# A change to a kernel

A Trainium2 kernel in Tile for eight cores. Each change is traced through the code before it is run; then its result is given, and at the end why.

## The inputs

From the reference program:

~~~python
kernel_name = 'mk_conv_preact_d2_conv_nchw64_r2_238195'
~~~

The reference program's inputs, by name, type and shape, before any split over the cores:

~~~text
x: bfloat16 [4, 32, 128, 128]
L0_conv_W_in: bfloat16 [255, 32]
L0_conv_W_dw: bfloat16 [85, 1, 3, 3]
L0_conv_fft_weight: bfloat16 [85, 1, 1, 8, 5]
L0_conv_W_out: bfloat16 [32, 85]
L1_conv_W_in: bfloat16 [255, 32]
L1_conv_W_dw: bfloat16 [85, 1, 3, 3]
L1_conv_fft_weight: bfloat16 [85, 1, 1, 8, 5]
L1_conv_W_out: bfloat16 [32, 85]
~~~

## The kernel

This version passes the check below.

~~~python
import numpy as np
import ml_dtypes
import concourse.bass as bass
import concourse.tile as tile
from contextlib import ExitStack
from concourse import mybir
from concourse.libnrt import get_dma_mask_from_physical, logical_to_physical_core_id, PhysicalAddress
BF = mybir.dt.bfloat16
F32 = mybir.dt.float32
U32 = mybir.dt.uint32
AF = mybir.ActivationFunctionType
ALU = mybir.AluOpType
HID, DIM = 85, 32
GN_EPS = 1e-5
def input_shard_spec():
    return {"x": (("core_a", "core_b"), None, "hbm", None)}
def _dft():
    rows, widx = [], []
    hh, ww = np.meshgrid(np.arange(8), np.arange(8), indexing="ij")
    for v in range(5):
        for u in range(8):
            if v in (0, 4):
                if u > 4:
                    continue
                ids = [(u, v)] if u in (0, 4) else [(u, v), (8 - u, v)]
            else:
                ids = [(u, v)]
            ph = 2 * np.pi * (u * hh + v * ww) / 8
            c, s = np.cos(ph), np.sin(ph)
            for b in ((c,) if (v in (0, 4) and u in (0, 4)) else (c, s)):
                rows.append((b / np.linalg.norm(b)).reshape(64))
                widx.append(ids)
    F = np.array(rows)
    assert F.shape == (64, 64) and np.allclose(F @ F.T, np.eye(64))
    S = np.zeros((40, 64))
    for f, ids in enumerate(widx):
        for (u, v) in ids:
            S[u * 5 + v, f] += 1.0 / len(ids)
    return F, S
def _consts():
    F, S = _dft()
    A = np.zeros((8, 2, 8, 2, 64))
    for p in range(2):
        A[:, p, :, p, :] = F.reshape(64, 8, 8).transpose(1, 2, 0)
    A = A.reshape(128, 128)
    cb = np.zeros((128, 512))
    cb[:, 0:128] = np.eye(128)
    cb[:, 128:256] = A
    cb[:, 256:384] = A.T
    cb[0:40, 384:448] = S
    cb[0:40, 448:512] = S
    k = np.arange(128)
    cf = (k[:, None] % 32 == k[None, :] % 32).astype(np.float32) / 16384.0
    return cb.astype(ml_dtypes.bfloat16), cf
def _peer(arm, r):
    me = arm.logical
    phys = logical_to_physical_core_id(me - me % 8 + r, arm.node_id_4)
    pa = PhysicalAddress.from_phys(phys, node_id=arm.node_id_4)
    return dict(pid=pa.pnc, routing_id=pa.rid, dma_engine_mask=get_dma_mask_from_physical(arm.pa.phys, phys))
def _engines(mask):
    return bin(mask).count("1")
def kernel(tc, ins, outs):
    nc = tc.nc
    cb_np, cf_np = _consts()
    cb_d = nc.inline_tensor(cb_np, name="cb")
    cf_d = nc.inline_tensor(cf_np, name="cf")
    x, out = ins["x"], outs[0]
    ET = mybir.EngineType
    GROUPS = [list(range(8))]
    with ExitStack() as es:
        pool = es.enter_context(tc.sbuf_pool(name="c", bufs=1))
        work = es.enter_context(tc.sbuf_pool(name="w", bufs=4))
        psA = es.enter_context(tc.psum_pool(name="pa", bufs=4))
        psB = es.enter_context(tc.psum_pool(name="pb", bufs=4))
        es.enter_context(tc.manual_schedule(engines={ET.PE, ET.Activation, ET.DVE, ET.Pool}))
        XB0 = pool.tile([128, 2, 1024], BF, name="XB0")
        XP = [pool.tile([128, 18, 130], BF, name=f"XP{l}") for l in range(2)]
        XS = [pool.tile([128, 2, 2, 512], BF, name=f"XS{l}") for l in range(2)]
        XH = [pool.tile([128, 2, 2, 4, 128], BF, name=f"XH{l}") for l in range(2)]
        HX = [pool.tile([128, 128], BF, name=f"HX{l}") for l in range(2)]
        st = [pool.tile([128, 2, n], F32, name=f"st{n}") for n in (2, 4)]
        sx = [pool.tile([128, 2, n], F32, name=f"sx{n}") for n in (2, 4)]
        X2 = pool.tile([128, 2048], BF, name="X2")
        obuf = [pool.tile([128, 2, 4, n], BF, name=f"obuf{i}") for i, n in enumerate((1024, 512, 256, 256))]
        cb = pool.tile([128, 512], BF, name="cbs")
        comb = pool.tile([128, 128], F32, name="cfs")
        msk = pool.tile([128, 2], F32, name="msks")
        mhalf = pool.tile([128, 1], F32, name="mhalf")
        for kr in range(2):
            nc.sync.dma_start(out=XB0[:, kr, :], in_=x[0, :, :, :].rearrange("c (j k r) w -> k j c (r w)", j=4, k=2)[kr])
        def load(l, q):
            W_in, W_dw, W_ff, W_out = (ins[f"L{l}_conv_{n}"] for n in ("W_in", "W_dw", "fft_weight", "W_out"))
            win = pool.tile([HID, 3, DIM], BF, name=f"win{l}")
            q.dma_start(out=win[:], in_=W_in[:, :].rearrange("(t o) c -> o t c", t=3))
            wdw = pool.tile([HID, 9], BF, name=f"wdw{l}")
            nc.sync.dma_start(out=wdw[:], in_=W_dw[:, :, :, :].rearrange("o u a b -> o (u a b)"))
            wff = pool.tile([HID, 40], BF, name=f"wff{l}")
            nc.sync.dma_start(out=wff[:], in_=W_ff[:, :, :, :, :].rearrange("o u t a b -> o (u t a b)"))
            wou = pool.tile([DIM, HID], BF, name=f"wou{l}")
            nc.sync.dma_start(out=wou[:], in_=W_out[:, :])
            return win, wdw, wff, wou
        nc.sync.dma_start(out=cb[:], in_=cb_d[:])
        raw0 = load(0, nc.sync)
        one = pool.tile([128, 1], F32, name="one")
        nc.vector.memset(one[:], 0.0)
        nc.scalar.activation(out=one[:], in_=one[:], func=AF.Gelu)
        nc.sync.dma_start(out=comb[:], in_=cf_d[:])
        rows_j = x[0, :, :, :].rearrange("c (j r) w -> r j c w", j=4)
        nc.sync.dma_start(out=XP[0][32:128, 0, 1:129], in_=rows_j[15, 0:3])
        nc.sync.dma_start(out=XP[0][0:96, 17, 1:129], in_=rows_j[0, 1:4])
        raw1 = load(1, nc.sync)
        for l in range(2):
            nc.gpsimd.memset(HX[l][:].bitcast(U32), 0)
        nc.gpsimd.memset(mhalf[:], -0.5)
        I, A, AT, E = cb[:, 0:128], cb[:, 128:256], cb[:, 256:384], cb[0:40, 384:512]
        def bank(a=False):
            return psA.tile([128, 512], F32, name="cv") if a else psB.tile([128, 512], F32, name="b")
        def warm(n):
            pt = bank(True)
            for _ in range(n):
                nc.tensor.matmul(pt[:], I, cb[:], start=True, stop=True)
        def repeat(l, raw):
            rep = pool.tile([HID, 3, 4, DIM], BF, name=f"rep{l}")
            (nc.vector if l else nc.gpsimd).tensor_copy(out=rep[:], in_=raw[0][:].unsqueeze(2).broadcast_to([HID, 3, 4, DIM]))
            return rep
        def diagonal(l, raw):
            dia = pool.tile([HID, 9, HID], BF, name=f"dia{l}")
            for e, t0, t1 in ((nc.gpsimd, 0, 9),) if l else ((nc.gpsimd, 0, 4), (nc.vector, 4, 9)):
                e.tensor_tensor(out=dia[:, t0:t1], in0=I[0:HID, 0:HID].unsqueeze(1).broadcast_to([HID, t1 - t0, HID]),
                                in1=raw[1][:, t0:t1].unsqueeze(2).broadcast_to([HID, t1 - t0, HID]), op=ALU.mult)
            return dia
        def evac(o, i, dve):
            if dve:
                nc.vector.tensor_copy(out=o, in_=i)
            else:
                nc.scalar.activation(out=o, in_=i, func=AF.Copy)
        def weights_a(l, raw, rep):
            _, _, wff, wou = raw
            lt = [rep[:, t].rearrange("o g c -> o (g c)") for t in range(3)]
            r = {}
            pt = bank(True)
            for t in range(2):
                nc.tensor.matmul(pt[:, HID * t:HID * t + HID], lt[1 + t], I[0:HID, 0:HID], start=True, stop=True)
            nc.tensor.matmul(pt[0:HID, 200:200 + DIM], wou[:], I[0:DIM, 0:DIM], start=True, stop=True)
            nc.tensor.matmul(pt[0:40, 240:240 + HID], wff[:], I[0:HID, 0:HID], start=True, stop=True)
            wft = pool.tile([40, HID], BF, name=f"wft{l}")
            nc.vector.tensor_copy(out=wft[:], in_=pt[0:40, 240:240 + HID])
            r["wo"] = pool.tile([HID, DIM], BF, name=f"wo{l}")
            nc.vector.tensor_copy(out=r["wo"][:], in_=pt[0:HID, 200:200 + DIM])
            r["wfg"] = pool.tile([128, 2, HID], F32, name=f"wfg{l}")
            nc.scalar.activation(out=r["wfg"][:], in_=pt[:, 0:2 * HID].rearrange("p (t o) -> p t o", t=2), func=AF.Copy)
            r["dc"] = pool.tile([HID, 1], F32, name=f"dc{l}")
            nc.vector.tensor_copy(out=r["dc"][:], in_=wff[:, 0:1])
            r["wft"] = wft
            return r
        def weights_r(l, r):
            pt = bank(l == 0)
            nc.tensor.matmul(pt[:, 0:HID], E, r["wft"][:], start=True, stop=True)
            r["wr"] = pool.tile([128, HID], F32, name=f"wr{l}")
            nc.vector.tensor_copy(out=r["wr"][:], in_=pt[:, 0:HID])
        def weights_b(l, rep, dia, r):
            r["wc"] = pool.tile([128, 9, HID], F32, name=f"wc{l}")
            for t0, n in ((0, 4), (4, 5)):
                pt = bank(l == 0)
                nc.tensor.matmul(pt[:, 0:n * HID], rep[:, 0].rearrange("o g c -> o (g c)"), dia[:, t0:t0 + n].rearrange("o t k -> o (t k)"),
                                 start=True, stop=True)
                evac(r["wc"][:, t0:t0 + n], pt[:, 0:n * HID].rearrange("p (t o) -> p t o", o=HID), l == 1)
        def exchange(l, edges):
            n = 2 + 2 * l
            with tc.collective(replica_groups=GROUPS, shared_outs=[sx[l][:], HX[l][:]], sems=2, stream=f"pair{l}") as cc:
                for arm in tc.SwitchCoreId([ET.Pool]):
                    rank = arm.logical % 8
                    t = _peer(arm, rank ^ 1)
                    e = _engines(t["dma_engine_mask"])
                    cc.remote_dma(sx[l][:], st[l][:], remote_sem=cc.sems[1], **t)
                    for src, dst in edges(rank % 2):
                        cc.remote_dma(dst, src, remote_sem=cc.sems[0], **t)
                    if l == 0:
                        nc.gpsimd.memset(msk[:, 0:1], float(rank % 2))
                        nc.gpsimd.memset(msk[:, 1:2], float(1 - rank % 2))
                    cc.wait_inc(cc.sems[1], e, acquire=[sx[l][:]])
                    cc.wait_inc(cc.sems[0], len(edges(rank % 2)) * e, acquire=[HX[l][:]])
        def own_stats(l):
            n = 2 + 2 * l
            ps = bank()
            nc.tensor.matmul(ps[:, 0:2 * n], comb[:], st[l][:].rearrange("p a n -> p (a n)"), start=True, stop=False)
            return ps
        def affine(l, w, ps, mid_pe, mid_dve):
            n = 2 + 2 * l
            nc.tensor.matmul(ps[:, 0:2 * n], comb[:], sx[l][:].rearrange("p a n -> p (a n)"), start=False, stop=True)
            mid_pe()
            m = pool.tile([128, 2], F32, name=f"mm{l}")
            nc.vector.tensor_reduce(out=m[:], in_=ps[:, 0:2 * n].rearrange("p (a n) -> p a n", a=2), axis=mybir.AxisListType.X, op=ALU.add)
            v = pool.tile([128, 2], F32, name=f"vv{l}")
            nc.vector.scalar_tensor_tensor(out=v[:, 0:1], in0=m[:, 0:1], scalar=m[:, 0:1], in1=m[:, 1:2], op0=ALU.mult, op1=ALU.subtract, reverse1=True)
            nc.vector.tensor_scalar(out=v[:, 1:2], in0=v[:, 0:1], scalar1=0.0, scalar2=GN_EPS, op0=ALU.max, op1=ALU.add)
            s = pool.tile([128, 1], F32, name=f"sc{l}")
            nc.gpsimd.tensor_tensor(out=s[:], in0=v[:, 1:2], in1=mhalf[:], op=ALU.pow)
            mhl = pool.tile([128, 2], BF, name=f"mhl{l}")
            nc.vector.tensor_scalar(out=mhl[:, 0:1], in0=m[:, 0:1], scalar1=-1.0, scalar2=None, op0=ALU.mult)
            nc.vector.scalar_tensor_tensor(out=mhl[:, 1:2], in0=m[:, 0:1], scalar=-1.0, in1=mhl[:, 0:1], op0=ALU.mult, op1=ALU.subtract)
            mid_dve()
            wg = pool.tile([128, HID], BF, name=f"wge{l}")
            nc.scalar.activation(out=wg[:], in_=w["wfg"][:, 1], func=AF.Copy, scale=s[:])
            wf = pool.tile([128, HID], BF, name=f"wfe{l}")
            nc.vector.tensor_scalar(out=wf[:], in0=w["wfg"][:, 0], scalar1=s[:], scalar2=None, op0=ALU.mult)
            wc = pool.tile([128, 9, HID], BF, name=f"wce{l}")
            nc.scalar.activation(out=wc[:, 0:4], in_=w["wc"][:, 0:4], func=AF.Copy, scale=s[:])
            nc.vector.tensor_scalar(out=wc[:, 4:9], in0=w["wc"][:, 4:9], scalar1=s[:], scalar2=None, op0=ALU.mult)
            mp = pool.tile([128, 2], F32, name=f"mp{l}")
            nc.gpsimd.tensor_tensor(out=mp[:], in0=m[:, 0:1].broadcast_to([128, 2]), in1=msk[:], op=ALU.mult)
            for i, p0, row in ((0, 0, 0), (1, 96, 17)):
                nc.gpsimd.tensor_scalar(out=XP[l][p0:p0 + 32, row, 1:129], in0=HX[l][p0:p0 + 32, :],
                                        scalar1=msk[p0:p0 + 32, i:i + 1], scalar2=mp[p0:p0 + 32, 1 - i:2 - i], op0=ALU.mult, op1=ALU.add)
            nc.gpsimd.tensor_copy(out=XP[l][:, :, 0:130:129], in_=m[:, 0:1].unsqueeze(1).broadcast_to([128, 18, 2]))
            return dict(w, wfe=wf, wge=wg, wce=wc, mhl=mhl, m=m)
        def gate_bias(l, w):
            pb = bank()
            for i in range(2):
                nc.tensor.matmul(pb[0:HID, 0:1], w["wge"][0:32, :], w["mhl"][0:32, i:i + 1], start=(i == 0), stop=(i == 1), tile_position=(0, 0))
            w["bg"] = pool.tile([HID, 1], F32, name=f"bg{l}")
            nc.vector.tensor_copy(out=w["bg"][:], in_=pb[0:HID, 0:1])
        def conv_bias(l, w):
            pb = bank(True)
            nc.tensor.matmul(pb[0:HID, 0:2], w["wfe"][0:32, :], w["mhl"][0:32, :], start=True, stop=True, tile_position=(0, 0))
            for t in range(9):
                nc.tensor.matmul(pb[0:HID, 2:4], w["wce"][0:32, t, :], w["mhl"][0:32, :], start=(t == 0), stop=(t == 8), tile_position=(0, 0))
            pc = pool.tile([HID, 2], F32, name=f"pc{l}")
            nc.vector.tensor_reduce(out=pc[:], in_=pb[0:HID, 0:4].rearrange("p (a b) -> p a b", b=2), axis=mybir.AxisListType.X, op=ALU.add)
            w["bc"] = pool.tile([HID, 1], F32, name=f"bc{l}")
            nc.vector.scalar_tensor_tensor(out=w["bc"][:], in0=pc[:, 0:1], scalar=w["dc"][:], in1=pc[:, 1:2], op0=ALU.mult, op1=ALU.add)
        xts = {}
        def trans_a(l, g, a=False):
            kr, hh = g
            p0 = bank(a)
            for s in range(4):
                nc.tensor.matmul(p0[:, 128 * s:128 * s + 128], XS[l][:, kr, hh, 128 * s:128 * s + 128], I, start=True, stop=True)
            xt = xts[l, g] = work.tile([128, 4, 128], BF, name="xt")
            evac(xt[:].rearrange("p s n -> p (s n)"), p0[:], False)
        def trans_b(l, g, a=False):
            kr, hh = g
            xt = xts[l, g]
            p1 = bank(a)
            for s in range(4):
                nc.tensor.matmul(p1[:, 128 * s:128 * s + 128], xt[:, s, :], A, start=True, stop=True)
            evac(XH[l][:, kr, hh].rearrange("p s n -> p (s n)"), p1[:], False)
        def halves(l, g):
            return l == 1 and g[0] == 1
        def gate_mix(l, w, g, ge, v2, pair):
            a, b = g
            other = [j for j in range(4) if j not in pair]
            pts = [bank() for _ in range(4)]
            for j in pair:
                P = slice(32 * j, 32 * j + 32)
                rhs = XS[l][P, a, b, :] if not halves(l, g) else XS[1][P, a].rearrange("p h (s r w) -> p r (h s) w", s=4, w=16)[:, 4 * b:4 * b + 4]
                o = pts[j][0:HID, :] if not halves(l, g) else pts[j][0:HID, :].rearrange("p (r s w) -> p r s w", r=4, w=16)
                nc.tensor.matmul(o, w["wge"][P, :], rhs, start=True, stop=True, tile_position=(32 * j, 0))
            for s in range(4):
                for j in other:
                    nc.tensor.matmul(pts[j][:, HID * s:HID * s + HID], XH[l][32 * j:32 * j + 32, a, b, s, :], w["wfe"][32 * j:32 * j + 32, :],
                                     start=True, stop=True, tile_position=(32 * j, 0))
            for j in pair:
                nc.scalar.activation(out=ge[:, j, :], in_=pts[j][0:HID, :], func=AF.Gelu, bias=w["bg"][:])
            for j in other:
                nc.vector.tensor_tensor(out=v2[:, j], in0=pts[j][:, 0:4 * HID].rearrange("p (s o) -> p s o", s=4),
                                        in1=w["wr"][:].unsqueeze(1).broadcast_to([128, 4, HID]), op=ALU.mult)
        def conv(l, w, g, cvs, taps):
            a, b = g
            for t in taps:
                dy, dx = t // 3, t % 3
                for j in range(4):
                    P = slice(32 * j, 32 * j + 32)
                    if not halves(l, g):
                        rhs = XP[l][P, 8 * a + dy:8 * a + dy + 8, 64 * b + dx:64 * b + dx + 64].rearrange("p r (s w) -> p s r w", w=16)
                        o = cvs[j][0:HID, :].rearrange("p (s r w) -> p s r w", s=4, w=16)
                    else:
                        rhs = XP[1][P, 8 * a + 4 * b + dy:8 * a + 4 * b + dy + 4, dx:dx + 128]
                        o = cvs[j][0:HID, :].rearrange("p (r w) -> p r w", w=128)
                    nc.tensor.matmul(o, w["wce"][P, t, :], rhs, start=(t == 0), stop=False, tile_position=(32 * j, 0))
        def inverse(l, w, g, cvs, v2s, ge, split=None):
            a, b = g
            fu = work.tile([HID, 4, 512], BF, name="fu")
            tm = work.tile([HID, 2, 512], BF, name="tm")
            def combine(j, c):
                if j % 2 == 0:
                    nc.vector.scalar_tensor_tensor(out=fu[:, j, c], in0=cvs[j][0:HID, c], scalar=w["bc"][:], in1=ge[:, j, c], op0=ALU.add, op1=ALU.mult)
                else:
                    nc.scalar.activation(out=tm[:, j // 2, c], in_=cvs[j][0:HID, c], func=AF.Identity, bias=w["bc"][:])
            def product(c, engines=(nc.vector, nc.vector)):
                for j, e in zip((1, 3), engines):
                    e.tensor_tensor(out=fu[:, j, c], in0=tm[:, j // 2, c], in1=ge[:, j, c], op=ALU.mult)
            for j in range(4):
                if not halves(l, g):
                    for s in range(4):
                        nc.tensor.matmul(cvs[j][0:HID, 128 * s:128 * s + 128], v2s[0][:, j, s, :], AT, start=False, stop=(s == 3))
                else:
                    o = cvs[j][0:HID, :].rearrange("p (r s w) -> p s r w", s=8, w=16)
                    for s in range(8):
                        nc.tensor.matmul(o[:, s], v2s[s // 4][:, j, s % 4, :], AT[:, 64 * b:64 * b + 64], start=False, stop=(s == 7))
                if not split:
                    combine(j, slice(0, 512))
            if not split:
                return fu, lambda: product(slice(0, 512))
            for c in split:
                for j in range(4):
                    combine(j, c)
                if c is not split[-1]:
                    product(c)
            return fu, lambda: product(split[-1])
        def wout(l, w, q, g, fu, c=slice(0, 512)):
            a, b = g
            po = bank()
            for j in range(4):
                nc.tensor.matmul(po[32 * j:32 * j + 32, c], w["wo"][:], fu[:, j, c], start=True, stop=True, tile_position=(0, 32 * j))
            if l == 0:
                nc.vector.scalar_tensor_tensor(out=XS[1][:, a, b, :], in0=po[:], scalar=1.0, in1=XS[0][:, a, b, :], op0=ALU.mult, op1=ALU.add,
                                               accum_out=st[1][:, 0, q:q + 1])
                strips = XS[1][:, a, b, :].rearrange("p (s r w) -> p r s w", s=4, w=16)
                nc.gpsimd.tensor_copy(out=XP[1][:, 1 + 8 * a:9 + 8 * a, 1 + 64 * b:65 + 64 * b].rearrange("p r (s w) -> p r s w", w=16), in_=strips)
                if a == 0:
                    nc.sync.dma_start(out=XP[1][0:96, 17, 1 + 64 * b:65 + 64 * b], in_=strips[32:128, 0])
                else:
                    nc.sync.dma_start(out=XP[1][32:128, 0, 1 + 64 * b:65 + 64 * b], in_=strips[0:96, 7])
            else:
                if halves(l, g):
                    r0, r1 = c.start // 128, c.stop // 128
                    row = 8 * a + 4 * b
                    o = X2[:, 128 * (row + r0):128 * (row + r1)].rearrange("p (r w) -> p r w", w=128)
                    i0, i1 = po[:, c].rearrange("p (r w) -> p r w", w=128), XP[1][:, 1 + row + r0:1 + row + r1, 1:129]
                else:
                    strips = lambda t: t.rearrange("p (s r w) -> p r s w", s=4, w=16)
                    o, i0, i1 = X2[:, 0:1024].rearrange("p (r s w) -> p r s w", r=8, w=16)[:, :, 4 * b:4 * b + 4], \
                        strips(po[:]), strips(XS[1][:, a, b, :])
                nc.vector.tensor_tensor(out=o, in0=i0, in1=i1, op=ALU.add)
        def square(q, g):
            jk = work.tile([128, 512], BF, name="jk")
            nc.scalar.activation(out=jk[:], in_=XS[1][:, g[0], g[1], :], func=AF.Square, accum_out=st[1][:, 1, q:q + 1])
        G = ((0, 0), (0, 1), (1, 0), (1, 1))
        def layer(l, w, jobs, before, after):
            ge, v2 = {}, {}
            def start(q, pair):
                if q not in ge:
                    ge[q] = work.tile([HID, 4, 512], BF, name="ge")
                    v2[q] = work.tile([128, 4, 4, HID], BF, name="v2")
                gate_mix(l, w, G[q], ge[q], v2[q], pair)
            first, second = (0, 1), (2, 3)
            start(0, first)
            conv_bias(l, w)
            prev = None
            stream = {0: {2: [(0, second)], 7: [(1, first)]}, 1: {1: [(1, second)], 6: [(2, first)]},
                      2: {1: [(2, second)], 5: [(3, first)]}, 3: {1: [(3, second)]}}
            if l == 1:
                stream[2][8] = stream[3].pop(1)
            for q, g in enumerate(G):
                at = dict(jobs.get(q, {}))
                for t, js in stream[q].items():
                    at[t] = [lambda j=j: start(*j) for j in js] + at.get(t, [])
                if q:
                    at[4] = at.get(4, []) + [lambda: wout(l, w, q - 1, G[q - 1], prev)] + ([lambda: square(q - 1, G[q - 1])] if l == 0 else [])
                cvs = [psA.tile([128, 512], F32, name="cv") for _ in range(4)]
                for t in range(9):
                    for f in at.get(t, []):
                        f()
                    conv(l, w, g, cvs, [t])
                for f in before[q]:
                    f()
                last = l == 1 and q == 3
                split = [slice(0, 256), slice(256, 512)] if last else None
                fu, rest = inverse(l, w, g, cvs, [v2[q]] if not halves(l, g) else [v2[2], v2[3]], ge[q], split)
                for f in after[q]:
                    f()
                if last:
                    wout(l, w, 3, g, fu, split[0])
                rest()
                prev = fu
                if last:
                    wout(l, w, 3, g, fu, split[1])
            if l == 0:
                wout(l, w, 3, G[3], prev)
                warm(3)
                square(3, G[3])
        rep0 = repeat(0, raw0)
        for kr in range(2):
            jk = work.tile([128, 1024], BF, name="jq")
            nc.scalar.activation(out=jk[:], in_=XB0[:, kr, :], func=AF.Square, accum_out=st[0][:, 1, kr:kr + 1])
            nc.vector.tensor_copy(out=XS[0][:, kr].rearrange("p h (s r w) -> p r (h s) w", s=4, w=16),
                                  in_=XB0[:, kr, :].rearrange("p (r s w) -> p r s w", s=8, w=16))
            jk = work.tile([128, 1024], BF, name="jr")
            nc.vector.tensor_scalar(out=jk[:], in0=XB0[:, kr, :], scalar1=1.0, scalar2=0.0, op0=ALU.mult, op1=ALU.add, accum_out=st[0][:, 0, kr:kr + 1])
        dia0 = diagonal(0, raw0)
        exchange(0, lambda odd: [(XB0[0:32, 0, 0:128], HX[0][96:128, :])] if odd else [(XB0[96:128, 1, 896:1024], HX[0][0:32, :])])
        warm(1)
        trans_a(0, G[0], True)
        w0 = weights_a(0, raw0, rep0)
        weights_b(0, rep0, dia0, w0)
        trans_a(0, G[1], True)
        ps0 = own_stats(0)
        trans_b(0, G[0], True)
        weights_r(0, w0)
        warm(1)
        for kr in range(2):
            nc.vector.tensor_copy(out=XP[0][:, 1 + 8 * kr:9 + 8 * kr, 1:129], in_=XB0[:, kr, :].rearrange("p (r w) -> p r w", w=128))
        rep1 = repeat(1, raw1)
        def peer0():
            trans_b(0, G[1], True)
            warm(2)
        w0 = affine(0, w0, ps0, peer0, lambda: None)
        gate_bias(0, w0)
        dia1 = diagonal(1, raw1)
        TA = lambda l, g: (lambda: trans_a(l, G[g]))
        TB = lambda l, g: (lambda: trans_b(l, G[g]))
        layer(0, w0, {}, [[TA(0, 2)], [TA(0, 3), TA(1, 0)], [TA(1, 1)], [TA(1, 2)]],
              [[TB(0, 2)], [TB(0, 3), TB(1, 0)], [TB(1, 1)], []])
        exchange(1, lambda odd: [(XP[1][0:32, 1, 1:129], HX[1][96:128, :])] if odd else [(XP[1][96:128, 16, 1:129], HX[1][0:32, :])])
        trans_a(1, G[3])
        w1 = weights_a(1, raw1, rep1)
        weights_b(1, rep1, dia1, w1)
        ps1 = own_stats(1)
        weights_r(1, w1)
        warm(3)
        w1 = affine(1, w1, ps1, lambda: warm(4), lambda: None)
        gate_bias(1, w1)
        layer(1, w1, {}, [[], [], [], []], [[TB(1, 2)], [TB(1, 3)], [], []])
        parts = ((0, 1024), (1024, 512), (1536, 256), (1792, 256))
        with tc.collective(replica_groups=GROUPS, shared_outs=[o[:] for o in obuf], sems=4, stream="gather") as cc:
            for arm in tc.SwitchCoreId([ET.Pool]):
                rank = arm.logical % 8
                if rank:
                    t = _peer(arm, 0)
                    for i, (c, n) in enumerate(parts):
                        for j in range(4):
                            cc.remote_dma(obuf[i][32 * (rank // 2):32 * (rank // 2) + 32, rank % 2, j], X2[32 * j:32 * j + 32, c:c + n],
                                          remote_sem=cc.sems[i], **t)
                else:
                    cc.wait_entry_barrier(synchronizes=[o[:] for o in obuf])
                    tot = 0
                    for r in range(1, 8):
                        src = logical_to_physical_core_id(arm.logical + r, arm.node_id_4)
                        tot += _engines(get_dma_mask_from_physical(src, arm.pa.phys))
                    for i, (c, n) in enumerate(parts):
                        dst = out[:, :, :, :].rearrange("b c (g r) w -> (b c) g (r w)", r=16)[:, :, c:c + n]
                        nc.gpsimd.dma_start(out=out[0, :, 0:64, :].rearrange("c (j r) w -> j c (r w)", j=4)[:, :, c:c + n], in_=X2[:, c:c + n])
                        cc.wait_inc(cc.sems[i], 4 * tot, acquire=[obuf[i][:]])
                        src = obuf[i][:].rearrange("p f j n -> p (f j) n")
                        nc.gpsimd.dma_start(out=dst[32:128], in_=src[32:128])
                        nc.gpsimd.dma_start(out=dst[0:32, 4:8], in_=src[0:32, 4:8])
~~~

## The check

Each version is built for the chip and then run in the instruction-level simulator with its race detector on. The run must end, and the outputs must be finite and agree with the reference within bounds. A version can fail by a data race, a semaphore race, a deadlock, NaN or inf, wrong values, a read of memory that it has not written, or a refusal by the build. The simulator fills memory that was never written with NaN and refuses most reads of bytes that still belong to an earlier tile. Tile gives a tile its slot at its first write; tiles of one tag take their slots in the order in which the code first writes them, while other ready work may be reordered; a deadlock over slots is found when the kernel is built.

## Change 1, to the kernel above

~~~diff
--- before.py
+++ after.py
@@ -39,9 +39,9 @@
     return F, S
 def _consts():
     F, S = _dft()
-    A = np.zeros((8, 2, 8, 2, 64))
+    A = np.zeros((2, 64, 2, 64))
     for p in range(2):
-        A[:, p, :, p, :] = F.reshape(64, 8, 8).transpose(1, 2, 0)
+        A[p, :, p, :] = F.T
     A = A.reshape(128, 128)
     cb = np.zeros((128, 512))
     cb[:, 0:128] = np.eye(128)
@@ -115,8 +115,8 @@
         I, A, AT, E = cb[:, 0:128], cb[:, 128:256], cb[:, 256:384], cb[0:40, 384:512]
         def bank(a=False):
             return psA.tile([128, 512], F32, name="cv") if a else psB.tile([128, 512], F32, name="b")
-        def warm(n):
-            pt = bank(True)
+        def warm(n, a=True):
+            pt = bank(a)
             for _ in range(n):
                 nc.tensor.matmul(pt[:], I, cb[:], start=True, stop=True)
         def repeat(l, raw):
@@ -221,7 +221,7 @@
             w["bg"] = pool.tile([HID, 1], F32, name=f"bg{l}")
             nc.vector.tensor_copy(out=w["bg"][:], in_=pb[0:HID, 0:1])
         def conv_bias(l, w):
-            pb = bank(True)
+            pb = bank()
             nc.tensor.matmul(pb[0:HID, 0:2], w["wfe"][0:32, :], w["mhl"][0:32, :], start=True, stop=True, tile_position=(0, 0))
             for t in range(9):
                 nc.tensor.matmul(pb[0:HID, 2:4], w["wce"][0:32, t, :], w["mhl"][0:32, :], start=(t == 0), stop=(t == 8), tile_position=(0, 0))
@@ -252,8 +252,8 @@
             pts = [bank() for _ in range(4)]
             for j in pair:
                 P = slice(32 * j, 32 * j + 32)
-                rhs = XS[l][P, a, b, :] if not halves(l, g) else XS[1][P, a].rearrange("p h (s r w) -> p r (h s) w", s=4, w=16)[:, 4 * b:4 * b + 4]
-                o = pts[j][0:HID, :] if not halves(l, g) else pts[j][0:HID, :].rearrange("p (r s w) -> p r s w", r=4, w=16)
+                rhs = XS[l][P, a, b, :] if not halves(l, g) else XS[1][P, a].rearrange("p h (s r w) -> p r (h s) w", s=8, w=8)[:, 4 * b:4 * b + 4]
+                o = pts[j][0:HID, :] if not halves(l, g) else pts[j][0:HID, :].rearrange("p (r s w) -> p r s w", r=4, w=8)
                 nc.tensor.matmul(o, w["wge"][P, :], rhs, start=True, stop=True, tile_position=(32 * j, 0))
             for s in range(4):
                 for j in other:
@@ -271,14 +271,39 @@
                 for j in range(4):
                     P = slice(32 * j, 32 * j + 32)
                     if not halves(l, g):
-                        rhs = XP[l][P, 8 * a + dy:8 * a + dy + 8, 64 * b + dx:64 * b + dx + 64].rearrange("p r (s w) -> p s r w", w=16)
-                        o = cvs[j][0:HID, :].rearrange("p (s r w) -> p s r w", s=4, w=16)
+                        rhs = XP[l][P, 8 * a + dy:8 * a + dy + 8, 64 * b + dx:64 * b + dx + 64].rearrange("p r (s w) -> p s r w", w=8)
+                        o = cvs[j][0:HID, :].rearrange("p (s r w) -> p s r w", s=8, w=8)
                     else:
                         rhs = XP[1][P, 8 * a + 4 * b + dy:8 * a + 4 * b + dy + 4, dx:dx + 128]
                         o = cvs[j][0:HID, :].rearrange("p (r w) -> p r w", w=128)
                     nc.tensor.matmul(o, w["wce"][P, t, :], rhs, start=(t == 0), stop=False, tile_position=(32 * j, 0))
-        def inverse(l, w, g, cvs, v2s, ge, split=None):
+        fences = []
+        def inverse(l, w, g, cvs, v2s, ge, phase, dve, split=None):
             a, b = g
+            hv = halves(l, g)
+            done = []
+            sync = mybir.DependencyInfo(mybir.DependencyClass.Sync, mybir.DependencyReason.DATA)
+            def rows(j0):
+                for s in range(8 if hv else 4):
+                    for h in ((1, 0) if phase == 0 else (0, 1)):
+                        j, H = j0 + (h ^ phase), slice(64 * h, 64 * h + 64)
+                        if hv:
+                            o, r = cvs[j][0:HID, :].rearrange("p (r s w) -> p s r w", s=16, w=8)[:, 2 * s + h], AT[H, 64 * h + 32 * b:64 * h + 32 * b + 32]
+                        else:
+                            o, r = cvs[j][0:HID, 128 * s + 64 * h:128 * s + 64 * h + 64], AT[H, H]
+                        m = nc.tensor.matmul(o, v2s[s // 4][H, j, s % 4, :], r, start=False, stop=(phase == 1 and s == (7 if hv else 3)),
+                                             tile_position=(64 * h, 0))
+                        if phase == 1 and not done:
+                            tc.add_manual_dep(m.ins, fences[-1], sync, reason="row tiles")
+                        done.append(m)
+            if phase == 0:
+                rows(0)
+                rows(2)
+                fence = work.tile([HID, 1], F32, name="fence")
+                f = dict(p=nc.gpsimd, d=nc.vector)[dve].memset(fence[:], 0)
+                tc.add_manual_dep(f.ins, done[-1].ins.name, sync, reason="row tiles")
+                fences.append(f.ins.name)
+                return
             fu = work.tile([HID, 4, 512], BF, name="fu")
             tm = work.tile([HID, 2, 512], BF, name="tm")
             def combine(j, c):
@@ -286,19 +311,14 @@
                     nc.vector.scalar_tensor_tensor(out=fu[:, j, c], in0=cvs[j][0:HID, c], scalar=w["bc"][:], in1=ge[:, j, c], op0=ALU.add, op1=ALU.mult)
                 else:
                     nc.scalar.activation(out=tm[:, j // 2, c], in_=cvs[j][0:HID, c], func=AF.Identity, bias=w["bc"][:])
-            def product(c, engines=(nc.vector, nc.vector)):
-                for j, e in zip((1, 3), engines):
-                    e.tensor_tensor(out=fu[:, j, c], in0=tm[:, j // 2, c], in1=ge[:, j, c], op=ALU.mult)
-            for j in range(4):
-                if not halves(l, g):
-                    for s in range(4):
-                        nc.tensor.matmul(cvs[j][0:HID, 128 * s:128 * s + 128], v2s[0][:, j, s, :], AT, start=False, stop=(s == 3))
-                else:
-                    o = cvs[j][0:HID, :].rearrange("p (r s w) -> p s r w", s=8, w=16)
-                    for s in range(8):
-                        nc.tensor.matmul(o[:, s], v2s[s // 4][:, j, s % 4, :], AT[:, 64 * b:64 * b + 64], start=False, stop=(s == 7))
+            def product(c):
+                for j in (1, 3):
+                    nc.vector.tensor_tensor(out=fu[:, j, c], in0=tm[:, j // 2, c], in1=ge[:, j, c], op=ALU.mult)
+            for j in (2, 0):
+                rows(j)
                 if not split:
                     combine(j, slice(0, 512))
+                    combine(j + 1, slice(0, 512))
             if not split:
                 return fu, lambda: product(slice(0, 512))
             for c in split:
@@ -315,8 +335,8 @@
             if l == 0:
                 nc.vector.scalar_tensor_tensor(out=XS[1][:, a, b, :], in0=po[:], scalar=1.0, in1=XS[0][:, a, b, :], op0=ALU.mult, op1=ALU.add,
                                                accum_out=st[1][:, 0, q:q + 1])
-                strips = XS[1][:, a, b, :].rearrange("p (s r w) -> p r s w", s=4, w=16)
-                nc.gpsimd.tensor_copy(out=XP[1][:, 1 + 8 * a:9 + 8 * a, 1 + 64 * b:65 + 64 * b].rearrange("p r (s w) -> p r s w", w=16), in_=strips)
+                strips = XS[1][:, a, b, :].rearrange("p (s r w) -> p r s w", s=8, w=8)
+                nc.gpsimd.tensor_copy(out=XP[1][:, 1 + 8 * a:9 + 8 * a, 1 + 64 * b:65 + 64 * b].rearrange("p r (s w) -> p r s w", w=8), in_=strips)
                 if a == 0:
                     nc.sync.dma_start(out=XP[1][0:96, 17, 1 + 64 * b:65 + 64 * b], in_=strips[32:128, 0])
                 else:
@@ -328,63 +348,54 @@
                     o = X2[:, 128 * (row + r0):128 * (row + r1)].rearrange("p (r w) -> p r w", w=128)
                     i0, i1 = po[:, c].rearrange("p (r w) -> p r w", w=128), XP[1][:, 1 + row + r0:1 + row + r1, 1:129]
                 else:
-                    strips = lambda t: t.rearrange("p (s r w) -> p r s w", s=4, w=16)
-                    o, i0, i1 = X2[:, 0:1024].rearrange("p (r s w) -> p r s w", r=8, w=16)[:, :, 4 * b:4 * b + 4], \
+                    strips = lambda t: t.rearrange("p (s r w) -> p r s w", s=8, w=8)
+                    o, i0, i1 = X2[:, 0:1024].rearrange("p (r s w) -> p r s w", r=8, w=8)[:, :, 8 * b:8 * b + 8], \
                         strips(po[:]), strips(XS[1][:, a, b, :])
                 nc.vector.tensor_tensor(out=o, in0=i0, in1=i1, op=ALU.add)
         def square(q, g):
             jk = work.tile([128, 512], BF, name="jk")
             nc.scalar.activation(out=jk[:], in_=XS[1][:, g[0], g[1], :], func=AF.Square, accum_out=st[1][:, 1, q:q + 1])
         G = ((0, 0), (0, 1), (1, 0), (1, 1))
-        def layer(l, w, jobs, before, after):
-            ge, v2 = {}, {}
-            def start(q, pair):
-                if q not in ge:
-                    ge[q] = work.tile([HID, 4, 512], BF, name="ge")
-                    v2[q] = work.tile([128, 4, 4, HID], BF, name="v2")
-                gate_mix(l, w, G[q], ge[q], v2[q], pair)
-            first, second = (0, 1), (2, 3)
-            start(0, first)
-            conv_bias(l, w)
-            prev = None
-            stream = {0: {2: [(0, second)], 7: [(1, first)]}, 1: {1: [(1, second)], 6: [(2, first)]},
-                      2: {1: [(2, second)], 5: [(3, first)]}, 3: {1: [(3, second)]}}
-            if l == 1:
-                stream[2][8] = stream[3].pop(1)
-            for q, g in enumerate(G):
-                at = dict(jobs.get(q, {}))
-                for t, js in stream[q].items():
-                    at[t] = [lambda j=j: start(*j) for j in js] + at.get(t, [])
-                if q:
-                    at[4] = at.get(4, []) + [lambda: wout(l, w, q - 1, G[q - 1], prev)] + ([lambda: square(q - 1, G[q - 1])] if l == 0 else [])
-                cvs = [psA.tile([128, 512], F32, name="cv") for _ in range(4)]
-                for t in range(9):
-                    for f in at.get(t, []):
-                        f()
-                    conv(l, w, g, cvs, [t])
-                for f in before[q]:
-                    f()
-                last = l == 1 and q == 3
-                split = [slice(0, 256), slice(256, 512)] if last else None
-                fu, rest = inverse(l, w, g, cvs, [v2[q]] if not halves(l, g) else [v2[2], v2[3]], ge[q], split)
-                for f in after[q]:
-                    f()
-                if last:
-                    wout(l, w, 3, g, fu, split[0])
-                rest()
-                prev = fu
-                if last:
-                    wout(l, w, 3, g, fu, split[1])
-            if l == 0:
-                wout(l, w, 3, G[3], prev)
-                warm(3)
-                square(3, G[3])
+        def layer(l, w, plan):
+            ge, v2, fus = {}, {}, {}
+            for q, steps in enumerate(plan):
+                g = G[q]
+                cvs = None
+                for k in steps.split():
+                    n = int(k[1]) if len(k) > 1 else None
+                    if k[0] == "J":
+                        if n not in ge:
+                            ge[n] = work.tile([HID, 4, 512], BF, name="ge")
+                            v2[n] = work.tile([128, 4, 4, HID], BF, name="v2")
+                        gate_mix(l, w, G[n], ge[n], v2[n], (0, 1) if k[2] == "a" else (2, 3))
+                    elif k == "C":
+                        conv_bias(l, w)
+                    elif k[0] == "I":
+                        split = [slice(0, 256), slice(256, 512)] if l == 1 and q == 3 else None
+                        fus[q] = inverse(l, w, g, cvs, [v2[q]] if not halves(l, g) else [v2[2], v2[3]], ge[q], n, k[2:], split)
+                    elif k == "R":
+                        fus[q][1]()
+                    elif k[0] == "W":
+                        c = {"": slice(0, 512), "a": slice(0, 256), "b": slice(256, 512)}[k[2:]]
+                        wout(l, w, n, G[n], fus[n][0], c)
+                    elif k[0] == "S":
+                        square(n, G[n])
+                    elif k[0] == "A":
+                        trans_a(n, G[int(k[2])])
+                    elif k[0] == "B":
+                        trans_b(n, G[int(k[2])])
+                    elif k[0] == "w":
+                        warm(n, False)
+                    else:
+                        if k == "0":
+                            cvs = [psA.tile([128, 512], F32, name="cv") for _ in range(4)]
+                        conv(l, w, g, cvs, [int(k)])
         rep0 = repeat(0, raw0)
         for kr in range(2):
             jk = work.tile([128, 1024], BF, name="jq")
             nc.scalar.activation(out=jk[:], in_=XB0[:, kr, :], func=AF.Square, accum_out=st[0][:, 1, kr:kr + 1])
-            nc.vector.tensor_copy(out=XS[0][:, kr].rearrange("p h (s r w) -> p r (h s) w", s=4, w=16),
-                                  in_=XB0[:, kr, :].rearrange("p (r s w) -> p r s w", s=8, w=16))
+            nc.vector.tensor_copy(out=XS[0][:, kr].rearrange("p h (s r w) -> p r (h s) w", s=8, w=8),
+                                  in_=XB0[:, kr, :].rearrange("p (r s w) -> p r s w", s=16, w=8))
             jk = work.tile([128, 1024], BF, name="jr")
             nc.vector.tensor_scalar(out=jk[:], in0=XB0[:, kr, :], scalar1=1.0, scalar2=0.0, op0=ALU.mult, op1=ALU.add, accum_out=st[0][:, 0, kr:kr + 1])
         dia0 = diagonal(0, raw0)
@@ -407,10 +418,10 @@
         w0 = affine(0, w0, ps0, peer0, lambda: None)
         gate_bias(0, w0)
         dia1 = diagonal(1, raw1)
-        TA = lambda l, g: (lambda: trans_a(l, G[g]))
-        TB = lambda l, g: (lambda: trans_b(l, G[g]))
-        layer(0, w0, {}, [[TA(0, 2)], [TA(0, 3), TA(1, 0)], [TA(1, 1)], [TA(1, 2)]],
-              [[TB(0, 2)], [TB(0, 3), TB(1, 0)], [TB(1, 1)], []])
+        layer(0, w0, ["J0a 0 1 J0b 2 3 J1a 4 A02 5 6 7 J1b 8 C I0p B02 I1 R A03",
+                      "0 J2a 1 2 3 4 5 J2b 6 7 8 I0p W0 B03 I1 R S0",
+                      "0 J3a 1 2 3 4 5 J3b 6 7 8 I0p W1 A10 I1 R B10 S1",
+                      "0 1 2 3 W2 S2 4 5 6 7 8 I0p A11 w1 I1 R B11 A12 W3 S3"])
         exchange(1, lambda odd: [(XP[1][0:32, 1, 1:129], HX[1][96:128, :])] if odd else [(XP[1][96:128, 16, 1:129], HX[1][0:32, :])])
         trans_a(1, G[3])
         w1 = weights_a(1, raw1, rep1)
@@ -420,7 +431,10 @@
         warm(3)
         w1 = affine(1, w1, ps1, lambda: warm(4), lambda: None)
         gate_bias(1, w1)
-        layer(1, w1, {}, [[], [], [], []], [[TB(1, 2)], [TB(1, 3)], [], []])
+        layer(1, w1, ["J0a 0 1 J0b 2 3 J1a 4 5 6 7 J1b 8 C I0p B12 I1 R",
+                      "0 J2a 1 2 3 4 5 J2b 6 7 8 I0p B13 W0 I1 R",
+                      "0 J3a 1 2 3 4 5 J3b 6 7 8 I0p W1 I1 R",
+                      "0 1 2 3 4 5 6 7 8 I0d W2 I1 W3a R W3b"])
         parts = ((0, 1024), (1024, 512), (1536, 256), (1792, 256))
         with tc.collective(replica_groups=GROUPS, shared_outs=[o[:] for o in obuf], sems=4, stream="gather") as cc:
             for arm in tc.SwitchCoreId([ET.Pool]):
~~~

### Trace

1. Hunks in order.
- `_consts`: A becomes block diagonal over (p, pixel) and (p, f).
- `warm` gains a bank choice; `conv_bias` moves from psA tag "cv" to psB tag "b".
- `gate_mix`, halves case: strips 8 wide.
- `conv`, non-halves case: 8 strips of 8 columns.
- `inverse` splits into phases 0 and 1, with K=64 row tiles, a "fence" tile and manual dependencies.
- `wout`: 8-wide strips, for the XP[1] copy, the XP[1] DMAs and X2.
- `layer` becomes an interpreter of step strings. The XS[0] fill uses 8-wide strips. Both plans are new.

2. Constants. `A[p, :, p, :] = F.T` has rows p*64 + 8h + w, because F's rows come from `reshape(64)` over (hh, ww). A 128-column chunk of XS must therefore hold two whole 8x8 patches. The fill `"p h (s r w) -> p r (h s) w", s=8, w=8` gives r=8, shape [128, 8, 16, 8], against XB0's `s=16, w=8`, also [128, 8, 16, 8]. Strip s sits at 64s + 8r + w, so chunk 0 holds strips 0 and 1. The columns of A stay (p, f), so E (S twice) and `wr` still match.

3. Layout in `conv`. The rhs is [32, 8 rows, 64] split into [32, s=8, r=8, w=8]; the output is `s=8, w=8`, r=8. These agree at 512 elements with three free dims, as before. `gate_mix` halves: rhs [32, 4, 16, 8] and output r=4, w=8, s=16, again 512. Both carry the same pixel order.

4. Algebra in `inverse`, non-halves. The old sum ran over 128 (p, f) rows; AT is block diagonal, so half H contributes only columns 64h to 64h+63 of chunk s. `cvs[j][0:HID, 128 * s + 64 * h:...]` takes v2[H, j, s] times `AT[H, H]`. Phase 0 covers j = j0 + h, so (0,h0), (1,h1), (2,h0), (3,h1). Phase 1 covers j = j0 + (h^1), so (1,h0), (0,h1), (3,h0), (2,h1). All eight pairs occur once.
Halves: `s=16, w=8` over 512 gives r=4; strip 2s+h of shape [85, 4, 8] takes 32 columns from 64h + 32b, which are patch rows 4b to 4b+3. For s=7, h=1: strip 15, v2s[1], chunk 3. This is right.

5. Operand legality. The lhsT [64, 85] and rhs [64, 64] or [64, 32] both start at partition 0 or 64, as `tile_position=(64 * h, 0)` says; the output starts at partition 0. The start flag is False everywhere in phases 0 and 1, and tap 0 of `conv` set the bits on all 512 columns. So each matmul adds.

6. Could two row tiles meet in one bank within a phase? Phase 0, rows(0): h=1 writes bank j=1 and h=0 writes bank j=0; rows(2): h=1 to 3, h=0 to 2. Each bank sees one 64-row tile, so none meet.
Between phases, bank 0 changes from rows 0-63 to rows 64-127. The fence memset depends on `done[-1]`, the last phase-0 matmul, and the first phase-1 matmul depends on `fences[-1]`. The Trainium skill says matmuls end in program order, so the last one's completion covers the earlier ones, and later phase-1 matmuls start after the first. Ordered.

7. Does conv to phase 0 cross row tiles without a fence? Tap 8 writes bank 1 from rows 32-63 and bank 2 from rows 64-95. Phase 0 writes bank 1 from rows 64-127 and bank 2 from rows 0-63. These are disjoint rows on one bank.
The first inverse matmul is `h` = 1 (order `(1, 0)`), bank 1, on rows 64-127. Conv j=2 and j=3 occupy those rows, so it follows them. TensorE's page states that matmuls start and end in program order, so conv j=1 ended before j=3. Bank 2 is touched by h=0 only in rows(2), which starts later than that first h=1 matmul. No semaphore stands between the two; a detector that wanted a semaphore here would object.
In q=0 the `C` matmuls sit between, on rows 0-31 into psB.

8. Phase 1 to the next trip. The next `cvs` tiles take psA slots once `combine` has read the old ones, so DVE and ACT reads order the change back to 32-row tiles. `combine(j)` and `combine(j+1)` come after rows(j) has written both banks in phase 1. Correct.

9. Manual dependency direction: `add_manual_dep(m.ins, fences[-1], ...)` and `add_manual_dep(f.ins, done[-1].ins.name, ...)` both put the later instruction first and the earlier one's name second, consistently. If the builder read them the other way, a cycle would follow; the printed lines do not settle that.

10. Cycles through engines: every fence stands after its matmul and before phase 1 in trace order, on Pool or, for `I0d`, DVE. Pool's earlier work (dia1, XP[1] copies) waits only on things earlier in order. No circle appears.

11. PSUM slots. psA holds the four cvs from tap 0 to `combine`, so nothing else in that span may take "cv": `conv_bias` and `w1` now use psB, as do A and B steps by default. `gate_mix` takes all four psB banks, each read by a following Gelu or multiply, so the next use can proceed. `w1` leaves an unread tile whose next slot user is a full-row PE matmul (`wout` has K=85 at row 0, transposes K=128); a full row span overlaps, so queue order is enough.

12. Plan order, layer 0. B02 (q0) follows A02 and precedes J2a (q1). A03 (q0), B03 (q1), J3a (q2). W0 (q1) precedes A10 (q2), W1 (q2) precedes A11 (q3), W2 (q3) precedes A12. J0b comes before I0p, and C before I1 uses `bc`. S0 to S3 follow W0 to W3, so all st[1] columns are written before `exchange(1)`.

13. Plan order, layer 1. B10 and B11 are done in layer 0; B12 (q0) precedes J2a (q1); B13 (q1) precedes J3a (q2). The halves inverse in q2 reads v2[3], whose J3a and J3b come before I0p. In q3, W3a follows the first split's product and W3b follows R. Parsing: "I0d" gives n=0, "d"; "W3a" gives n=3, "a"; a digit has n None. `fus[q]` is None after I0 and a pair after I1, before any W.

14. `wout`: XS[1] strips [128, 8, 8, 8] match XP's `w=8` view. The DMA takes [96, 8, 8] into [96, 64], the same 64 elements in column order. X2's view has s=16 and slice 8b to 8b+8, matching `strips(po[:])`. "fence" adds a few bytes with a writer and no reader.

15. Weighing. No wrong index, unwritten read or slot cycle was found. The riskiest new access is the first phase-0 matmul into bank 1 from rows 64-127 right after conv wrote it from rows 32-63. `for h in ((1, 0) if phase == 0 else (0, 1))` queues it behind conv j=3 on shared rows. The forecast is a pass; a PSUM conflict report at that place is the main doubt.

Verdict before the run: it passes the check (chance of passing: 69 in 100).

### Result

The version passed the check.

## Why change 1 passed

A near version deadlocked:

~~~text
concourse.bass_interp.DeadlockException: Deadlock detected!
Tile cv_3889 (needed by I-3890, InstMatmult from kernel.py::121) is waiting for a slot of tag 'cv' (without tag= or offset=, a tile's tag is its name) of pool 'pa' (bufs=4); all of that tag's slots are held by cv_3814, cv_3815, cv_3816, cv_3817.
If the tiles on a line above must be live at the same time, raise bufs= for their tag or give some of them another tag.
Core 0, ins I-3893, InstMatmult from kernel.py::294 deadlocked waiting for instruction I-3890, InstMatmult from kernel.py::121 to start in instruction I-3893
[cut]
~~~

From that version to this one:

~~~diff
--- before.py
+++ after.py
@@ -116,6 +116,6 @@
         def bank(a=False):
             return psA.tile([128, 512], F32, name="cv") if a else psB.tile([128, 512], F32, name="b")
-        def warm(n):
-            pt = bank(True)
+        def warm(n, a=True):
+            pt = bank(a)
             for _ in range(n):
                 nc.tensor.matmul(pt[:], I, cb[:], start=True, stop=True)
@@ -386,5 +386,5 @@
                         trans_b(n, G[int(k[2])])
                     elif k[0] == "w":
-                        warm(n)
+                        warm(n, False)
                     else:
                         if k == "0":
~~~

The place that could most easily have broken is `w1` in layer 0's last plan string, `I0p A11 w1 I1 R`. At that point `cvs` holds four "cv" tiles, and psA has `bufs=4`. Their last readers, the `combine` calls, come only in phase 1, under `I1`. A fifth "cv" tile before `I1` can get a slot only after those reads. The PE is under `manual_schedule`, so the phase-1 matmuls stand behind the warm matmul.

The near version called `warm(n)`, which took `bank(True)`. Its message shows that circle: cv_3889, needed by I-3890, waits while cv_3814 to cv_3817 hold all the slots, and I-3893 waits for I-3890 to start. By the line numbers of the printed hunks, `kernel.py::121` is the matmul in `warm` and `kernel.py::294` the matmul in `rows`, so I-3890 is the warm matmul and I-3893 a phase-1 matmul queued behind it. The rule, that a tag has only `bufs` slots, comes from the message and the code.

`warm(n, False)` with `pt = bank(a)` puts the tile under psB's tag "b", whose earlier tiles can drain without `I1`. The other "cv" user that the plan runs inside a layer, `conv_bias`, now uses `bank()`. The `warm(3)` and `warm(4)` calls between the layers keep "cv" safely, because layer 0's `combine` reads precede them and need nothing from them.

The new row tiles are ordered by the fence between phases 0 and 1.

The trace in hindsight. Step 11 decided it: it states that psA holds four cvs until `combine` and that `w1` and `conv_bias` now use psB, which avoids the circle in the near version's message. Step 9 left the argument order of `add_manual_dep` open; the pass shows that the calls as written close no cycle. Step 7 left open whether the detector objects to bank 1 passing from conv's rows 32-63 to phase 0's rows 64-127 without a semaphore; in this run it raised nothing. On a chip that handover was not run.

To carry over. When a filler step is placed among matmuls whose accumulators fill every slot of a PSUM tag, check which tag its tile takes and whether those accumulators' last readers depend on matmuls queued behind it on the PE.
